# A change to a kernel

A Trainium2 kernel in Tile for eight cores. Each change is traced through the code before it is run; then its result is given, and at the end why.

## The reference

~~~python
import numpy as np
import jax
import jax.numpy as jnp
def _softmax(x, axis=-1):
    return jax.nn.softmax(x, axis=axis)
def _gelu(x):
    return jax.nn.gelu(x, approximate=True)
def _silu(x):
    return jax.nn.silu(x)
def _sigmoid(x):
    return jax.nn.sigmoid(x)
def _layernorm(x, axis=-1, eps=1e-05):
    m = jnp.mean(x, axis=axis, keepdims=True)
    v = jnp.var(x, axis=axis, keepdims=True)
    return (x - m) / jnp.sqrt(v + eps)
def _scatter_add(tgt, idx, src, axis=0):
    return tgt.at[idx].add(src)
def _segment_sum(src, seg, n):
    return jax.ops.segment_sum(src, seg, n)
kernel_name = 'mk_sandwich_d1_jaxref_r4_a9b903'
def setup_float32(seed: int=0):
    np.random.seed(seed)
    _w = jnp.asarray
    def _L0_attn_setup():
        import jax, jax.numpy as jnp
        import numpy as np
        N_HEADS = 16
        WINDOW = 64
        GLOBAL_IDX = np.array([0])
        def _global_local_mask(seq_len):
            i = jnp.arange(seq_len)[:, None]
            j = jnp.arange(seq_len)[None, :]
            g = jnp.asarray(GLOBAL_IDX)
            row_global = jnp.isin(jnp.arange(seq_len), g)
            allowed = (jnp.abs(i - j) <= WINDOW) | row_global[:, None] | row_global[None, :]
            return allowed
        key = jax.random.key(0)
        ks = jax.random.split(key, 9)
        B, S, D = (1, 512, 256)
        w = 0.02
        return {'x': jax.random.normal(ks[0], (B, S, D), jnp.float32), 'Wq': jax.random.normal(ks[1], (D, D), jnp.float32) * w, 'bq': jnp.zeros((D,), jnp.float32), 'Wk': jax.random.normal(ks[2], (D, D), jnp.float32) * w, 'bk': jnp.zeros((D,), jnp.float32), 'Wv': jax.random.normal(ks[3], (D, D), jnp.float32) * w, 'bv': jnp.zeros((D,), jnp.float32), 'Wo': jax.random.normal(ks[4], (D, D), jnp.float32) * w, 'bo': jnp.zeros((D,), jnp.float32)}
    _L0_attn_in = _L0_attn_setup()
    def _L0_ffn_setup():
        import jax, jax.numpy as jnp
        import numpy as np
        B, N, D = (4, 512, 256)
        SPARSITY = 0.01
        key = jax.random.key(0)
        k1, k2, k3 = jax.random.split(key, 3)
        x = jax.random.normal(k1, (B, N, D), dtype=jnp.float32)
        spatial = jax.random.normal(k2, (D, D), dtype=jnp.float32) * 0.02
        freq = jnp.fft.fft(spatial, axis=-1)
        k = int(D * SPARSITY)
        mag = jnp.abs(freq)
        kth = jax.lax.top_k(mag, k)[0][:, -1:]
        w_sparse = jnp.where(mag >= kth, freq, 0.0 + 0j)
        bias = jax.random.normal(k3, (D,), dtype=jnp.float32) * 0.01
        return {'x': x, 'w_freq_real': jnp.real(w_sparse).astype(jnp.float32), 'w_freq_imag': jnp.imag(w_sparse).astype(jnp.float32), 'bias': bias}
    _L0_ffn_in = _L0_ffn_setup()
    _d = {'L0_attn_x': _L0_attn_in['x'], 'L0_attn_Wq': _L0_attn_in['Wq'], 'L0_attn_bq': _L0_attn_in['bq'], 'L0_attn_Wk': _L0_attn_in['Wk'], 'L0_attn_bk': _L0_attn_in['bk'], 'L0_attn_Wv': _L0_attn_in['Wv'], 'L0_attn_bv': _L0_attn_in['bv'], 'L0_attn_Wo': _L0_attn_in['Wo'], 'L0_attn_bo': _L0_attn_in['bo'], 'L0_ffn_w_freq_real': _L0_ffn_in['w_freq_real'], 'L0_ffn_w_freq_imag': _L0_ffn_in['w_freq_imag'], 'L0_ffn_bias': _L0_ffn_in['bias']}
    _x0 = _d['L0_attn_x']
    _d['L0_attn_x'] = jax.random.normal(jax.random.fold_in(jax.random.key(0), 1), (1, 4096, 256), dtype=_x0.dtype)
    del _x0
    return _d
def reference_float32(L0_attn_x, L0_attn_Wq, L0_attn_bq, L0_attn_Wk, L0_attn_bk, L0_attn_Wv, L0_attn_bv, L0_attn_Wo, L0_attn_bo, L0_ffn_w_freq_real, L0_ffn_w_freq_imag, L0_ffn_bias):
    def _L0_attn_ref(x, Wq, bq, Wk, bk, Wv, bv, Wo, bo):
        import jax, jax.numpy as jnp
        import numpy as np
        N_HEADS = 16
        WINDOW = 64
        GLOBAL_IDX = np.array([0])
        def _global_local_mask(seq_len):
            i = jnp.arange(seq_len)[:, None]
            j = jnp.arange(seq_len)[None, :]
            g = jnp.asarray(GLOBAL_IDX)
            row_global = jnp.isin(jnp.arange(seq_len), g)
            allowed = (jnp.abs(i - j) <= WINDOW) | row_global[:, None] | row_global[None, :]
            return allowed
        B, S, D = x.shape
        H = N_HEADS
        Dh = D // H
        scale = Dh ** (-0.5)
        q = (x @ Wq + bq).reshape(B, S, H, Dh)
        k = (x @ Wk + bk).reshape(B, S, H, Dh)
        v = (x @ Wv + bv).reshape(B, S, H, Dh)
        scores = jnp.einsum('bqhd,bkhd->bhqk', q, k) * scale
        allowed = _global_local_mask(S)
        scores = jnp.where(allowed[None, None], scores, -jnp.inf)
        attn = jax.nn.softmax(scores, axis=-1)
        out = jnp.einsum('bhqk,bkhd->bqhd', attn, v).reshape(B, S, D)
        return out @ Wo + bo
    def _L0_ffn_ref(x, w_freq_real, w_freq_imag, bias):
        import jax, jax.numpy as jnp
        import numpy as np
        B, N, D = (4, 512, 256)
        SPARSITY = 0.01
        w = jax.lax.complex(w_freq_real, w_freq_imag)
        x_freq = jnp.fft.fft(x, axis=-1)
        y_freq = jnp.einsum('bnd,do->bno', x_freq, w)
        y = jnp.real(jnp.fft.ifft(y_freq, axis=-1))
        return y + bias
    x = L0_attn_x
    x = x + _layernorm(_L0_attn_ref(_layernorm(x, axis=-1), L0_attn_Wq, L0_attn_bq, L0_attn_Wk, L0_attn_bk, L0_attn_Wv, L0_attn_bv, L0_attn_Wo, L0_attn_bo), axis=-1)
    x = x + _layernorm(_L0_ffn_ref(_layernorm(x, axis=-1), L0_ffn_w_freq_real, L0_ffn_w_freq_imag, L0_ffn_bias), axis=-1)
    return x
_drawn_inputs = setup_float32
def setup_float32(seed=0):
    import zlib
    import numpy as np
    out = dict(_drawn_inputs(seed))
    spreads = {'L0_attn_bq': (0.0, 0.8),
     'L0_attn_bk': (0.0, 0.8),
     'L0_attn_bv': (0.0, 0.1),
     'L0_attn_bo': (0.0, 0.1)}
    factors = {'L0_attn_Wq': 7.05, 'L0_attn_Wk': 6.71, 'L0_ffn_bias': 7.063}
    for name, (base, spread) in spreads.items():
        noise = np.random.default_rng([zlib.crc32(name.encode()), seed]).standard_normal(out[name].shape)
        drawn = base * np.exp(spread * noise) if base else spread * noise
        out[name] = jnp.asarray(drawn.astype(out[name].dtype))
    for name, factor in factors.items():
        out[name] = (out[name] * factor).astype(out[name].dtype)
    return out
def setup_inputs():
    return {k: jnp.asarray(v).astype(jnp.bfloat16) for k, v in setup_float32(0).items()}
def reference(**inputs):
    out = reference_float32(**{k: v.astype(jnp.float32) for k, v in inputs.items()})
    return jax.tree.map(lambda v: v.astype(jnp.bfloat16), out)
~~~

## The kernel

This version passes the check below. Parts that the changes do not touch are left out, as marked.

~~~python
import numpy as np
import ml_dtypes
import concourse.bass as bass
import concourse.tile as tile
from concourse import mybir
from concourse.libnrt import PhysicalAddress
from concourse.replica_groups import get_dma_mask_from_physical, logical_to_physical_core_id
F32 = mybir.dt.float32
BF = mybir.dt.bfloat16
I32 = mybir.dt.int32
OP = mybir.AluOpType
AF = mybir.ActivationFunctionType
AX = mybir.AxisListType
ENG = mybir.EngineType
D = 256
H = 16
EPS = 1e-5
SCALE = 0.25
VSCALE = 2.0**-20
REC_LIMIT = 1e36
def input_shard_spec():
    return {}
def _bf(a):
    return np.ascontiguousarray(a.astype(ml_dtypes.bfloat16))
def _consts():
    p = np.arange(128)
    kk = (p % 64)[:, None]
    f = np.arange(64)[None, :]
    mask_l = (f >= kk).astype(np.float32)
    mask_r = (f <= kk).astype(np.float32)
    ident = np.eye(128, dtype=np.float32)
    hm = np.zeros((128, 2, 16), np.float32)
    for c in range(2):
        hm[p, c, c * 8 + p // 16] = 1.0
    sel = np.zeros((128, 16), np.float32)
    sel[p, p % 16] = 1.0
    dmask = np.zeros((128, 256), np.float32)
    for h in range(16):
        dmask[h, 16 * h : 16 * h + 16] = 1.0
    ob = np.zeros((128, 32), np.float32)
    ob[0:64, 0:16] = 1.0
    ob[64:128, 16:32] = 1.0
    e0 = np.zeros((128, 512), np.float32)
    e0[0, :] = 1.0
    cb = np.concatenate(
        [ident, mask_l, mask_r, hm.reshape(128, 32), sel, dmask, ob, e0], axis=1
    )
    evn = ((p % 32) < 16).astype(np.float32)[:, None]
    cf = np.concatenate([evn, 1.0 - evn], axis=1)
    tab = np.ones((8, 128, 12), np.float32)
    tab[0, :, 0] = 0.0
    tab[0, 0, 1] = 0.0
# ... lines 53 to 64 left out
    dft = dft.reshape(4, 2, 128, 256).transpose(0, 2, 1, 3)
    eye16 = np.zeros((128, 16), np.float32)
    eye16[p % 16 == p, :] = np.eye(16, dtype=np.float32)
    cf = np.concatenate([np.repeat(cf[None], 8, 0), tab, np.repeat(eye16[None], 8, 0)], axis=2)
    cf = np.ascontiguousarray(cf, np.float32).view(ml_dtypes.bfloat16)
    cb = np.repeat(_bf(cb)[None], 8, 0)
    cb = np.ascontiguousarray(np.concatenate([cf, cb], axis=2))
    r, c = np.arange(128)[:, None], np.arange(256)[None, :]
    band = (c - r >= 0) & (c - r <= 128)
    sm = np.stack([band & (c > 64), band, band & (c < 192)], axis=1)
    return cb, cf.shape[2], _bf(dft), _bf(np.where(sm, 0.0, -1e30))
class _Rec:
    def __init__(self, real, ready):
        self.real = real
        self.ops = []
        self.merge = True
        self.ready = ready
        self.boost = 0.0
        self.live = False
        self.rel = 0.0
    def engine(self, name):
        rec = self
        class _E:
            def __getattr__(self, meth):
                def call(*a, **k):
                    if rec.live:
                        return getattr(rec.real[name], meth)(*a, **k)
                    rec.add(name, meth, a, k)
                return call
        return _E()
    def brk(self):
        self.merge = False
    @staticmethod
    def region(ap):
        sz = mybir.dt.size(ap.dtype) // 2 if hasattr(mybir.dt, "size") else (2 if ap.dtype == F32 else 1)
        (ps, pn), rest = ap.ap[0], ap.ap[1:]
        p0 = ap.offset // ps
        off = ap.offset % ps if ps else ap.offset
        idx = np.array([off], np.int64)
        for st, n in rest:
            if st == 0 or n == 1:
                continue
            idx = (idx[:, None] + (np.arange(n) * st)[None, :]).ravel()
        if sz == 2:
            idx = np.concatenate([idx * 2, idx * 2 + 1])
        if "PSUM" in str(ap.space):
            idx = np.unique(idx // 1024)
        return ap.tensor.name, p0 // 16, (p0 + pn + 15) // 16, idx
    @staticmethod
    def is_ap(v):
        return hasattr(v, "start_partition") and hasattr(v, "ap")
    def cost(self, eng, meth, out, a, k):
        n = int(np.prod(out.shape[1:]))
        psum = "PSUM" in str(out.space) or any(self.is_ap(v) and "PSUM" in str(v.space) for v in a)
        if eng == "PE":
            if out.shape[0] <= 64 and n > 16:
                return n * 0.19 + 2
            return n * 0.5 + 20
# ... lines 123 to 150 left out
    def add(self, eng, meth, a, k):
        aps = [v for v in a if self.is_ap(v)]
        outs = []
        if "out" in k:
            outs.append(k["out"])
            ins_ = aps
        else:
            outs.append(aps[0])
            ins_ = aps[1:]
        if "accum_out" in k:
            outs.append(k["accum_out"])
        ins_ = ins_ + [v for n, v in k.items() if n not in ("out", "accum_out") and self.is_ap(v)]
        real = self.real[eng]
        dur = self.cost(eng, meth, outs[0], a, k)
        cols = 0.0
        if eng == "PE":
            mv = k["rhs"] if "rhs" in k else ins_[-1]
            cols = int(np.prod(mv.shape[1:])) * mv.shape[0] / 128.0
        self.put(eng, lambda: getattr(real, meth)(*a, **k), ins_, outs, dur, cols=cols)
    def put(self, eng, fn, reads, writes, dur, lat=None, cols=0.0):
        rd = [self.region(v) for v in reads]
        wr = [self.region(v) for v in writes]
        last = self.ops[-1] if self.ops else None
        if eng == "PE" and self.merge and last is not None and last["eng"] == "PE" and last["wr"][0][0] == wr[0][0] and last["tag"] == wr[0][0]:
            last["fns"].append(fn)
            last["rd"] += rd
            last["wr"] += wr
            last["dur"] += dur
            last["cols"] += cols
        else:
            self.ops.append(dict(eng=eng, fns=[fn], rd=rd, wr=wr, dur=dur + (40 if eng == "PE" else 0), lat=lat, tag=wr[0][0] if wr else None, boost=self.boost, cols=cols, rel=self.rel))
        self.merge = True
    def deps(self):
        wmap, readers = {}, {}
        W = 16384
        for i, o in enumerate(self.ops):
            d = set()
            for nm, a, b, idx in o["rd"]:
                m = wmap.get(nm)
                if m is not None:
                    d.update(np.unique(m[a:b][:, idx]).tolist())
            for nm, a, b, idx in o["rd"]:
# ... lines 193 to 210 left out
            o["dep"] = d
            o["r0"] = max([o["rel"]] + [self.ready.get(nm, 0.0) for nm, *_ in o["rd"]])
    def schedule(self):
        self.deps()
        ops = self.ops
        n = len(ops)
        succ = [[] for _ in range(n)]
        for i, o in enumerate(ops):
            for j in o["dep"]:
                succ[j].append(i)
        HOP = {"PE": 200.0, "ACT": 150.0, "DVE": 140.0, "Pool": 150.0}
        def hop(i, j):
            if ops[i]["lat"] is not None:
                return ops[i]["lat"]
            if ops[i]["eng"] == "PE" and ops[j]["eng"] == "PE":
                return 0.0
            return HOP[ops[i]["eng"]]
        cp = [0.0] * n
        for i in range(n - 1, -1, -1):
            cp[i] = ops[i]["dur"] + max([0.0] + [hop(i, j) + cp[j] for j in succ[i]])
        prio = [cp[i] + ops[i]["boost"] for i in range(n)]
        left = [len(o["dep"]) for o in ops]
        rdy = [o["r0"] for o in ops]
        free = {e: 6400.0 if e == "Pool" else 0.0 for e in HOP}
        avail = {e: [] for e in HOP}
        for i in range(n):
            if left[i] == 0:
                avail[ops[i]["eng"]].append(i)
        order = []
        while len(order) < n:
            best = None
            for e, lst in avail.items():
                if not lst:
                    continue
                t = max(free[e], min(rdy[i] for i in lst))
                if best is None or t < best[0]:
                    best = (t, e)
            t, e = best
            i = max((i for i in avail[e] if rdy[i] <= t + 1e-6), key=lambda i: (prio[i], -i))
            avail[e].remove(i)
            free[e] = t + ops[i]["dur"]
            ops[i]["t"] = t
            order.append(i)
            for j in succ[i]:
                rdy[j] = max(rdy[j], free[e] + hop(i, j))
                left[j] -= 1
                if left[j] == 0:
                    avail[ops[j]["eng"]].append(j)
        self.span = max(free.values())
        return order
    def issue(self):
        for i in self.schedule():
            for f in self.ops[i]["fns"]:
                f()
def kernel(tc, ins, outs):
    nc = tc.nc
    SR, GR = nc.scalar, nc.gpsimd
    out = outs[0].rearrange("o s d -> (o s) d")
    x = ins["L0_attn_x"].rearrange("o s d -> (o s) d")
    cb_np, ncf, dft_np, sm_np = _consts()
    cb_d = nc.inline_tensor(cb_np, name="k_cb")
# ... lines 272 to 276 left out
    ):
        bigs = [pm.tile([128, 2, 512], F32, name=f"big{i}") for i in range(2)]
        ms = {n: pm.tile([128, 512], F32, name="m_" + n) for n in ("uv", "po", "py", "pt")}
# ... lines 280 to 282 left out
        def big(name):
            nbig[0] += 1
            return bigs[nbig[0] % 2][:]
        def ps(name, tag, shape, dt=F32):
            v = ms[tag][:] if tag in ("uv", "po", "py", "pt") else ms[tag]
            if dt == BF:
                v = v.bitcast(BF)
            f = int(np.prod(shape[1:]))
            v = v[0 : shape[0], 0:f]
            if len(shape) == 3:
                v = v.rearrange("p (a b) -> p a b", a=shape[1])
            elif len(shape) == 4:
                v = v.rearrange("p (a b c) -> p a b c", a=shape[1], b=shape[2])
            return v
        ntile = [0]
        live_tiles = {}
        def wkt(shape, dt, name):
            if rec_.live:
                if name not in live_tiles:
                    live_tiles[name] = sb.tile(list(shape), dt, name="live_" + name)
                return live_tiles[name]
            ntile[0] += 1
            return sb.tile(list(shape), dt, name=f"{name}_{ntile[0]}")
        pid = nc.sync.partition_id()
        xmA = sb.tile([128, 2, 256], BF, name="xmA")
        xmB = sb.tile([128, 2, 256], BF, name="xmB")
        xm = [xmB[:, 0, :], xmB[:, 1, :], xmA[:, 0, :], xmA[:, 1, :]]
        xh = sb.tile([128, 256], BF, name="xh")
        x0 = sb.tile([1, 256], BF, name="x0")
        cbt = sb.tile([128, cb_np.shape[2]], BF, name="cb")
        cft = cbt[:, 0:ncf].bitcast(F32)
        cf = cft[:, 0:2]
        tab = cft[:, 2:24]
        eye16 = cft[0:16, 24:40]
        cb = cbt[:, ncf:]
        dft = sb.tile([128, 2, 2, 256], BF, name="dft")
        dfn = sb.tile([128, 2, 256], BF, name="dfn")
        cen = sb.tile([128, 2, 256], BF, name="cen")
        w4 = {n: sb.tile([128, 2, 256], BF, name=n) for n in ("Wq", "Wk", "Wv", "Wo", "wr", "wi")}
        rows = sb.tile([128, 4, 256], BF, name="rows")
        BO = sb.tile([128, 256], BF, name="BO")
        BI = sb.tile([128, 256], BF, name="BI")
        BIB = sb.tile([128, 256], BF, name="BIB")
        PG = sb.tile([128, 512], BF, name="PG")
        V0B = sb.tile([128, 256], BF, name="V0B")
        VB = sb.tile([128, 10, 8, 32], BF, name="VB")
        R0 = sb.tile([16, 8, 130], F32, name="R0")
        def wload(eng, n, key):
            eng.dma_start(w4[n][:], ins[key].rearrange("(c p) n -> p c n", p=128))
        KB = 1000.0
# ... lines 333 to 336 left out
        V, S, G, T = (rec_.engine(e) for e in ("DVE", "ACT", "Pool", "PE"))
        ready[V0B[:].tensor.name] = 6500.0
        xv = lambda st, n: x[bass.ds(st, n), :]
        zt = sb.tile([128, 256], BF, name="zt")
        nc.vector.memset(zt[:].bitcast(F32), 0.0)
        nc.vector.memset(rows[:].bitcast(F32), 0.0)
        wload(SR, "Wk", "L0_attn_Wk")
# ... lines 344 to 354 left out
        GR.dma_start(x0[:], x[0:1, :])
        for i, n in enumerate(("attn_bq", "attn_bv", "attn_bo", "ffn_bias")):
            GR.dma_start(rows[0:1, i, :], ins["L0_" + n].rearrange("(o n) -> o n", o=1))
        GR.dma_start(dfn[:], dft_d[2])
# ... lines 359 to 362 left out
        for t_ in (BO, BI):
            G.memset(t_[:].bitcast(F32), 0.0)
        ident = cb[:, 0:128]
        mask_l = cb[:, 128:192]
        mask_r = cb[:, 192:256]
        hm = cb[:, 256:288].rearrange("p (c h) -> p c h", c=2)
        sel = cb[:, 288:304]
        dmask = cb[:, 304:560]
        ob = cb[:, 560:592]
        e0 = cb[:, 592:1104]
        eps = sb.tile([128, 1], F32, name="eps")
        V.memset(eps[:], EPS)
        xn = sb.tile([128, 5, 256], BF, name="xn")
        xn0 = sb.tile([1, 256], BF, name="xn0")
        xnT = sb.tile([128, 2, 642], BF, name="xnT")
        QE = sb.tile([128, 2, 512], BF, name="QE")
        QO = sb.tile([128, 2, 512], BF, name="QO")
        KP = sb.tile([128, 2, 640], BF, name="KP")
        VP = sb.tile([128, 10, 128], BF, name="VP")
        OB = sb.tile([128, 10, 32], BF, name="OB")
        Q0B = sb.tile([128, 2, 16], BF, name="Q0B")
        K0B = sb.tile([128, 2, 16], BF, name="K0B")
        PT = sb.tile([128, 8, 1536], BF, name="PT")
        woc = sb.tile([128, 2, 256], BF, name="woc")
        Mw = sb.tile([128, 2, 256], BF, name="Mw")
        part = sb.tile([16, 130], F32, name="part")
        recv = sb.tile([128, 4, 8, 256], BF, name="recv")
        res = [sb.tile([128, 256], BF, name=f"res{t}") for t in range(4)]
        A0 = sb.tile([128, 2], F32, name="A0")
        fl = sb.tile([1, 8], F32, name="fl")
        FL = sb.tile([1, 8, 8], F32, name="FL")
        bad = sb.tile([1, 1], I32, name="bad")
        V.memset(fl[:], 0.0)
        srcs = {t: (xm[t], xn[:, t, :], 128) for t in range(4)}
        srcs[4] = (xh[:], xn[:, 4, :], 128)
        srcs[5] = (x0[:], xn0[:], 1)
        def warm(n, cols, rel):
            for i in range(n):
                rec_.brk()
                rec_.rel = rel + i * (cols * 0.8 + 5.0)
                T.matmul(ps("warm", "uv", (128, cols)), lhsT=zt[:, 0:128], rhs=zt[:, 0:cols], start=True, stop=True, skip_group_check=True)
            rec_.rel = 0.0
            rec_.brk()
        def ln0(group, name):
            for t in group:
                src, dst, pp = srcs[t]
                st = wkt([128, 6], F32, "st")
                mv = wkt([128, 2], F32, "lmv")
                lg = wkt([128, 1], F32, "llg")
                rr = wkt([128, 1], F32, "lrr")
                V.bn_stats(st[0:pp, :], src)
                V.bn_aggr(mv[0:pp, :], st[0:pp, :])
                S.activation(lg[0:pp, :], mv[0:pp, 1:2], AF.Ln, bias=eps[0:pp, :])
                S.activation(rr[0:pp, :], lg[0:pp, :], AF.Exp, scale=-0.5)
                V.tensor_scalar(dst, src, mv[0:pp, 0:1], rr[0:pp, :], op0=OP.subtract, op1=OP.mult)
        def stage(t):
            halo = t == 3
            src = [t] + ([4] if halo else [])
            pT = [ps("pT", "pt", (128, 2, 128), BF), ps("pT", "py", (128, 2, 128), BF)]
            for i, s in enumerate(src):
                for c in range(2):
                    T.transpose(pT[i][:, c, :], xn[:, s, 128 * c : 128 * c + 128], ident)
            c0 = 64 + 128 * t
            V.tensor_copy(xnT[:, :, c0 : c0 + 128], pT[0])
# ... lines 427 to 430 left out
            pk = ps("pk", "po", (128, 2, kn))
            pq = ps("pq", "uv", (128, 2, 128))
            for c in range(2):
                cs = slice(128 * c, 128 * c + 128)
                for kt in range(2):
                    T.matmul(pq[:, c, :], lhsT=w4["Wq"][:, kt, cs], rhs=xnT[:, kt, c0 : c0 + 128], start=kt == 0, stop=False)
                T.matmul(pq[:, c, :], lhsT=rows[:, 0, cs], rhs=e0[:, 0:128], start=False, stop=True)
            for c in range(2):
                cs = slice(128 * c, 128 * c + 128)
                for kt in range(2):
                    T.matmul(pk[:, c, :], lhsT=w4["Wk"][:, kt, cs], rhs=xnT[:, kt, k0 : k0 + kn], start=kt == 0, stop=kt == 1)
            q0 = 128 * t
            qc = wkt([128, 2, 128], BF, "qc")
            S.copy(qc[:], pq)
            V.tensor_scalar(QE[:, :, q0 : q0 + 128], qc[:], cf[:, 0:1], None, op0=OP.mult)
            V.tensor_scalar(QO[:, :, q0 : q0 + 128], qc[:], cf[:, 1:2], None, op0=OP.mult)
            if t in (3, 1):
                S.copy(KP[:, :, k0 : k0 + kn], pk)
            else:
                V.tensor_copy(KP[:, :, k0 : k0 + kn], pk)
        def trans0():
            px = ps("px", "py", (128, 2, 2), BF)
            for c in range(2):
                T.transpose(px[:, c, 0:1], xn0[:, 128 * c : 128 * c + 128], cb[0:1, 0:1])
            V.tensor_copy(xnT[:, :, 640], px[:, :, 0])
        wv = w4["Wv"][:].rearrange("p c (g e d) -> p c g e d", e=2, d=16)
        def vproj(b0, name):
            p4 = ps("pv4", "py", (128, 512))
            p1 = ps("pv1", "pt", (128, 128))
            for j in range(5):
# ... lines 461 to 465 left out
                for kt in range(2):
                    for e in range(2):
                        T.matmul(
# ... lines 469 to 472 left out
                            stop=kt == 1,
                            skip_group_check=True,
                        )
            if b0 == 5:
# ... lines 477 to 485 left out
        def token0():
            qk0 = ps("qk0", "pt", (128, 2, 2))
            for c in range(2):
                cs = slice(128 * c, 128 * c + 128)
                for j, wn in enumerate(("Wq", "Wk")):
                    for kt in range(2):
                        T.matmul(qk0[:, c, j : j + 1], lhsT=w4[wn][:, kt, cs], rhs=xnT[:, kt, 640:641], start=kt == 0, stop=(kt == 1 and j == 1))
                    if j == 0:
                        T.matmul(qk0[:, c, 0:1], lhsT=rows[:, 0, cs], rhs=e0[:, 0:1], start=False, stop=True)
            qk0s = sb.tile([128, 2, 2], BF, name="qk0s")
            V.tensor_copy(qk0s[:], qk0[:])
            G.tensor_tensor(Q0B[:], hm, qk0s[:, :, 0:1].broadcast_to((128, 2, 16)), OP.mult)
            G.tensor_tensor(K0B[:], hm, qk0s[:, :, 1:2].broadcast_to((128, 2, 16)), OP.mult)
            x0r = sb.tile([128, 2, 16], BF, name="x0r")
            G.tensor_copy(x0r[:], xnT[:, :, 640:641].broadcast_to((128, 2, 16)))
            pv0 = ps("pv0", "pt", (16, 256))
            for kt in range(2):
                T.matmul(pv0[:], lhsT=x0r[:, kt, :], rhs=w4["Wv"][:, kt, :], start=kt == 0, stop=kt == 1)
            V.scalar_tensor_tensor(V0B[0:16, :], pv0[:], VSCALE, dmask[0:16, :], op0=OP.mult, op1=OP.mult)
            G.tensor_tensor(OB[:], ob.unsqueeze(1).broadcast_to((128, 10, 32)), tab[:, 0:10].unsqueeze(2).broadcast_to((128, 10, 32)), OP.mult)
        def pgl(q0):
            pg = ps("pg", "py", (16, 256))
            k = 0
            for c in range(2):
                for QX in (QE, QO):
                    T.matmul(pg[:], lhsT=K0B[:, c, :], rhs=QX[:, c, q0 : q0 + 256], start=k == 0, stop=k == 3)
                    k += 1
            S.activation(PG[0:16, q0 : q0 + 256], pg[:], AF.Exp, scale=SCALE)
        slot = [0, 192, 576, 960, 1344]
        units = [(4, 0), (4, 1)] + [(s, i) for s in (3, 2, 1) for i in range(4)] + [(0, 0), (0, 1)]
        NU = len(units)
        upsum = {}
        PTe = PT[:].rearrange("p (c g) f -> p g c f", c=2)
        def scores(k):
            s, i = units[k]
            u = big("u")
            upsum[k] = u
            if s in (0, 4):
                parts = [(0, 0, 0, 64), (1, 64, 0, 128)] if s == 0 else [(8, 0, 384, 128), (9, 128, 448, 64)]
                todo = [(192 * c + off, c, b, q0, n) for c in range(2) for b, off, q0, n in parts]
                gp = i
            else:
                c, gp = i // 2, i % 2
                todo = [(192 * j, c, 2 * s + j, 64 * (2 * s + j) - 128, 192) for j in range(2)]
            for off, c, b, q0, n in todo:
                for g2 in range(2):
                    g = 2 * gp + g2
                    rs = slice(32 * g, 32 * g + 32)
                    for e, QX in enumerate((QE, QO)):
                        T.matmul(
                            u[64 * e : 64 * e + 64, g2, off : off + n],
                            lhsT=KP[rs, c, 64 * b : 64 * b + 64],
                            rhs=QX[rs, c, q0 : q0 + n],
                            start=True,
                            stop=True,
                            skip_group_check=True,
                        )
        def expo(k):
            s, i = units[k]
            u = upsum[k]
            if s in (0, 4):
                dst = PTe[:, 2 * i : 2 * i + 2, :, slot[s] : slot[s] + 192]
                S.activation(dst, u[:, :, 0:384].rearrange("p g (c f) -> p g c f", c=2), AF.Exp, scale=SCALE)
            else:
                pr = 2 * i
                S.activation(PT[:, pr : pr + 2, slot[s] : slot[s] + 384], u[:, :, 0:384], AF.Exp, scale=SCALE)
        def mask(k):
            s, i = units[k]
            if s in (0, 4):
                m = mask_r if s == 0 else mask_l
                mb = m.unsqueeze(1).unsqueeze(1).broadcast_to((128, 2, 2, 64))
                a0 = PTe[:, 2 * i : 2 * i + 2, :, slot[s] : slot[s] + 64]
                a1 = PTe[:, 2 * i : 2 * i + 2, :, slot[s] + 128 : slot[s] + 192]
                V.tensor_tensor(a0, a0, mb, OP.mult)
                G.tensor_tensor(a1, a1, mb, OP.mult)
            else:
                pr = 2 * i
                pv4 = PT[:, pr : pr + 2, slot[s] : slot[s] + 384].rearrange("p g (j f) -> p g j f", j=2)
                mb = lambda m: m.unsqueeze(1).unsqueeze(1).broadcast_to((128, 2, 2, 64))
                V.tensor_tensor(pv4[:, :, :, 0:64], pv4[:, :, :, 0:64], mb(mask_l), OP.mult)
                G.tensor_tensor(pv4[:, :, :, 128:192], pv4[:, :, :, 128:192], mb(mask_r), OP.mult)
        def ptloc(b, pr, f0, n):
            s, j = b // 2, b % 2
            if s == 0:
                off = (f0 - 128) if j == 0 else 64 + (f0 - 64)
            elif s == 4:
                off = f0 if j == 0 else 128 + f0
            else:
                off = 192 * j + f0
            return PT[:, pr, slot[s] + off : slot[s] + off + n]
        uvp = {}
        def pv_tile(t):
            uv = ps("uv", "uv" if t else "uv0", (128, 2, 2, 128))
            uvp[t] = uv
            plan = [(2 * t, 128, 64, 0), (2 * t + 1, 64, 128, 0), (2 * t + 2, 0, 128, 0), (2 * t + 3, 0, 64, 64)]
            for c in range(2):
                for w in range(2):
                    lh = V0B if w == 0 else dmask
                    T.matmul(uv[:, w, c, :], lhsT=lh[:, 128 * c : 128 * c + 128], rhs=PG[:, 128 * t : 128 * t + 128], start=(c == 0 and w == 0), stop=False, skip_group_check=True)
            for c in range(2):
                rec_.brk()
                for i, (b, f0, n, o) in enumerate(plan):
                    for w in range(2):
                        for g in range(4):
                            pr = 4 * c + g
                            gs = slice(32 * g, 32 * g + 32)
                            lh = VB[:, b, pr, :] if w == 0 else OB[:, b, :]
                            T.matmul(uv[gs, w, c, o : o + n], lhsT=lh, rhs=ptloc(b, pr, f0, n), start=False, stop=(i == 3), skip_group_check=True)
        def prep():
            for c in range(2):
                st = wkt([128, 6], F32, "wst")
                mv = wkt([128, 2], F32, "wmv")
                V.bn_stats(st[:], w4["Wo"][:, c, :])
                V.bn_aggr(mv[:], st[:])
                V.tensor_scalar(woc[:, c, :], w4["Wo"][:, c, :], mv[:, 0:1], None, op0=OP.subtract)
                rec_.brk()
            bcol = ps("bcol", "po", (128, 2, 3))
            for c in range(2):
                for k in range(3):
                    T.matmul(bcol[:, c, k : k + 1], lhsT=rows[:, 1 + k, 128 * c : 128 * c + 128], rhs=e0[:, 0:1], start=True, stop=True)
            bcs = sb.tile([128, 2, 3], BF, name="bcs")
            V.tensor_copy(bcs[:], bcol)
            pbb = ps("pbb", "po", (1, 2, 256))
            for c in range(2):
                T.matmul(pbb[:, 0, :], lhsT=bcs[:, c, 0:1], rhs=woc[:, c, :], start=c == 0, stop=False)
            for c in range(2):
                T.matmul(pbb[:, 0, :], lhsT=bcs[:, c, 1:2], rhs=cen[:, c, :], start=False, stop=c == 1)
            for c in range(2):
                T.matmul(pbb[:, 1, :], lhsT=bcs[:, c, 2:3], rhs=cen[:, c, :], start=c == 0, stop=c == 1)
            S.copy(BO[0:1, :], pbb[:, 0, :])
            S.copy(BI[0:1, :], pbb[:, 1, :])
            pbi = ps("pbi", "po", (128, 256))
            T.matmul(pbi, lhsT=e0[:, 0:128], rhs=BI[:], start=True, stop=True)
            S.copy(BIB[:], pbi)
        def prep_m():
            PQ = sb.tile([128, 2, 2, 256], BF, name="PQ")
            for oc in range(2):
                os_ = slice(128 * oc, 128 * oc + 128)
                pp = bigs[oc][:, 0, :].rearrange("p (a f) -> p a f", a=2)
                for which, terms in enumerate(((("wr", dft[:, 0]), ("wi", dft[:, 1])), (("wi", dft[:, 0]), ("wr", dfn[:])))):
                    k = 0
                    for wn, fm in terms:
                        for dc in range(2):
                            T.matmul(pp[:, which, :], lhsT=w4[wn][:, dc, os_], rhs=fm[:, dc, :], start=k == 0, stop=k == 3)
                            k += 1
                    rec_.brk()
                S.activation(PQ[:, oc, :, :], pp, AF.Copy, scale=1.0 / 256.0)
            for mc in range(2):
                ms_ = slice(128 * mc, 128 * mc + 128)
                pm_ = bigs[mc][:, 1, 0:256]
                k = 0
                for w, fm in ((0, dft[:, 0]), (1, dfn[:])):
                    for oc in range(2):
                        T.matmul(pm_, lhsT=PQ[:, oc, w, ms_], rhs=fm[:, oc, :], start=k == 0, stop=k == 3)
                        k += 1
                V.tensor_copy(Mw[:, mc, :], pm_)
        def row0_partial():
# ... lines 643 to 645 left out
            mx = sb.tile([16, 1], F32, name="mx0")
            V.reduce_max(part[:, 128:129], ps0[:], axis=AX.X)
            G.tensor_scalar(mx[:], part[:, 128:129], -SCALE, 0.0, op0=OP.mult, op1=OP.add)
            P0 = sb.tile([16, 512], BF, name="P0")
# ... lines 650 to 654 left out
            P0T = sb.tile([128, 4, 16], BF, name="P0T")
# ... lines 656 to 662 left out
        def row0_combine():
            gm = sb.tile([16, 1], F32, name="gm")
            V.reduce_max(gm[:], R0[:, :, 128], axis=AX.X)
            dd = sb.tile([16, 8], F32, name="dd")
            V.tensor_scalar(dd[:], R0[:, :, 128], gm[:], None, op0=OP.subtract)
            ww = sb.tile([16, 8], F32, name="ww")
            S.activation(ww[:], dd[:], AF.Exp, scale=SCALE)
            sw = sb.tile([16, 8], F32, name="sw")
            tot = sb.tile([16, 1], F32, name="tot")
# ... lines 672 to 674 left out
            wn = sb.tile([16, 8], F32, name="wn")
            V.tensor_scalar(wn[:], ww[:], tot[:], None, op0=OP.mult)
            dg = sb.tile([16, 8, 16], BF, name="dg")
# ... lines 678 to 682 left out
            yb = sb.tile([128, 2, 16], BF, name="yb")
# ... lines 684 to 687 left out
            om = sb.tile([16, 256], BF, name="om")
# ... lines 689 to 694 left out
        dmask_one = sb.tile([128, 1], BF, name="ones1")
        V.memset(dmask_one[:], 1.0)
        def rstd(var, name, sgn, bias=None):
            lg = wkt([128, 1], F32, name + "l")
            r = wkt([128, 1], F32, name + "r")
            S.activation(lg[:], var, AF.Ln, bias=eps[:] if bias is None else bias)
            S.activation(r[:], lg[:], AF.Exp, scale=sgn)
            return r
        def bnst(src, name):
            st = wkt([128, 6], F32, name + "s")
            mv = wkt([128, 2], F32, name + "m")
            V.bn_stats(st[:], src)
            V.bn_aggr(mv[:], st[:])
            return mv
        goods = []
        def post(t):
            uv = uvp[t]
            lr = wkt([128, 2, 2, 128], F32, "lr")
            ls, rec = lr[:, 0], lr[:, 1]
            S.activation(ls, uv[:, 1, :, :], AF.Ln, scale=VSCALE)
            S.activation(rec, ls, AF.Exp, scale=-1.0)
            AT = wkt([128, 2, 128], BF, "AT")
            V.tensor_tensor(AT[:], uv[:, 0, :, :], rec, OP.mult)
            if t == 0:
                V.scalar_tensor_tensor(AT[:, :, 0], AT[:, :, 0], tab[:, 11:12], A0[:], op0=OP.mult, op1=OP.add)
            rec_.brk()
            goods.append(lr)
            tail(AT, xm[t], res[t][:], "" if t else "0")
        def tail(AT, xsrc, dst, sx):
# ... lines 724 to 737 left out
            XT = wkt([128, 2, 128], BF, "XT")
            S.copy(XT[:], pt[:, 0:2, :])
            py = ps("py", "py" + sx, (128, 256))
# ... lines 741 to 750 left out
        def flag_send():
            pf = ps("pf", "po", (1, 512))
            for i, g in enumerate(goods):
                hi = g[:].rearrange("p a b c -> p (a b c)").bitcast(BF).rearrange("p (f k) -> p f k", k=2)[:, :, 1]
                T.matmul(pf, lhsT=dmask_one[:], rhs=hi, start=i == 0, stop=i == len(goods) - 1)
                rec_.brk()
            gd = wkt([1, 512], F32, "gd")
            V.tensor_scalar(gd[:], pf, REC_LIMIT, None, op0=OP.is_le)
            V.tensor_reduce(fl[:, 0:1], gd[:], axis=AX.X, op=OP.min)
            rec_.put("Pool", lambda: cc.remote_dma_broadcast_einops(FL[:], fl[:], remote_sem=cc.sems[5], repeat="R p f -> S p R f"), [fl[:]], [FL[:]], 100.0, lat=2500.0)
        def flag_recv():
            rec_.put("Pool", lambda: cc.wait_inc(cc.sems[5], 16, acquire=[FL[:]]), [], [FL[:]], 60.0)
            fm = wkt([1, 1], F32, "fm")
            V.tensor_reduce(fm[:], FL[:, :, 0], axis=AX.X, op=OP.min)
            V.tensor_scalar(bad[:], fm[:], 0.5, None, op0=OP.is_lt)
        def slow():
            rec_.live = True
            xA = sb.tile([128, 2, 4224], BF, name="s_xA")
            kA = sb.tile([128, 2, 4224], BF, name="s_kA")
            vA = sb.tile([128, 33, 256], BF, name="s_vA")
            sm = sb.tile([128, 3, 256], BF, name="s_sm")
# ... lines 772 to 797 left out
            for i in range(32):
# ... lines 799 to 814 left out
                U = ps("U", "py", (128, 256))
                for g in range(4):
# ... lines 817 to 829 left out
                    P = wkt([128, 4, 256], BF, f"s_P{g % 2}")
# ... lines 831 to 837 left out
                    PX = wkt([128, 8, 128], BF, "s_PX")
# ... lines 839 to 844 left out
                S.activation(ef[:], ef[:], AF.Exp, scale=SCALE)
                V.tensor_scalar(ev[:], ef[:], 1.0 / VSCALE, None, op0=OP.mult)
                V.tensor_tensor(su[:], su[:], ef[:], OP.add)
                V.reciprocal(su[:], su[:])
                eT = ps("eT", "pt", (16, 128), BF)
                T.transpose(eT, ev[:], ident)
                eS = wkt([16, 128], BF, "s_eT")
                V.tensor_copy(eS[:], eT)
                Ug = ps("Ug", "uv", (128, 256))
                T.matmul(Ug, lhsT=eS[:], rhs=V0B[0:16, :], start=True, stop=True)
                Us = wkt([128, 256], F32, "s_U")
                S.copy(Us[:], U)
                V.tensor_tensor(Us[:], Us[:], Ug, OP.add)
                Ub = wkt([128, 256], BF, "s_Ub")
                V.tensor_tensor(Ub[:].rearrange("p (h d) -> p h d", d=16), Us[:].rearrange("p (h d) -> p h d", d=16), su[:].unsqueeze(2).broadcast_to((128, 16, 16)), OP.mult)
                aT = ps("aT", "pt", (128, 2, 128), BF)
                for c in range(2):
                    T.transpose(aT[:, c, :], Ub[:, 128 * c : 128 * c + 128], ident)
                AT = wkt([128, 2, 128], BF, "s_AT")
                V.tensor_copy(AT[:], aT)
                if i == 0:
                    V.scalar_tensor_tensor(AT[:, :, 0], AT[:, :, 0], tab[:, 11:12], A0[:], op0=OP.mult, op1=OP.add)
                xt = wkt([128, 256], BF, "s_xt")
                nc.gpsimd.dma_start(xt[:], x[128 * i : 128 * i + 128, :])
# ... lines 869 to 871 left out
        def phys(arm, r):
            base = arm.logical - arm.logical % 8
            return PhysicalAddress.from_phys(logical_to_physical_core_id(base + r, arm.node_id_4), node_id=arm.node_id_4)
        def mask_of(a, b):
            return get_dma_mask_from_physical(a.phys, b.phys)
        ov = out.rearrange("(c t p) d -> t p c d", c=8, t=4)
        def gather(ts):
            def go():
                for arm in tc.SwitchCoreId([ENG.Pool, ENG.SP], n=128):
                    me = arm.logical % 8
                    dst = phys(arm, 0)
                    if me == 0:
                        n = sum(bin(mask_of(phys(arm, r), dst)).count("1") for r in range(1, 8))
                        for t in ts:
                            cc.wait_inc(cc.sems[t], n, acquire=[recv[:, t]])
                        for t in ts:
                            nc.sync.dma_start(ov[t][:, 0:1], res[t][:].unsqueeze(1))
                            nc.sync.dma_start(ov[t][:, 1:8], recv[:, t, 1:8])
                    else:
                        for t in ts:
                            cc.remote_dma(recv[:, t, me, :], res[t][:], remote_sem=cc.sems[t], pid=dst.pnc, routing_id=dst.rid, dma_engine_mask=mask_of(arm.pa, dst))
            rec_.put("Pool", go, [res[t][:] for t in ts], [recv[:, t] for t in ts], 700.0)
        groups = [list(range(8))]
        with (
            tc.collective(replica_groups=groups, shared_outs=[R0[:], recv[:], FL[:]], sems=6) as cc,
            tc.manual_schedule(engines={ENG.PE, ENG.DVE, ENG.Activation, ENG.Pool}),
        ):
            def unit(k):
                scores(k)
                expo(k)
                mask(k)
            warm(18, 256, 800.0)
            warm(6, 256, 5300.0)
            prep_m()
            ln0((3, 4), "lA")
            stage(3)
            ln0((2, 5), "lB")
            unit(0)
            unit(1)
            stage(2)
# ... lines 912 to 920 left out
            for k in range(6, 10):
                unit(k)
            row0_partial()
            vproj(0, "B")
            pgl(0)
            rec_.put("Pool", lambda: cc.remote_dma_broadcast_einops(R0[:], part[:], remote_sem=cc.sems[4], repeat="R p f -> S p R f"), [part[:]], [R0[:]], 100.0, lat=2500.0)
            prep()
            pv_tile(3)
            post(3)
            for k in range(10, 14):
                unit(k)
            pv_tile(2)
            post(2)
            unit(14)
            unit(15)
            rec_.put("Pool", lambda: cc.wait_inc(cc.sems[4], 16, acquire=[R0[:]]), [], [R0[:]], 60.0)
            row0_combine()
            gather((3,))
            gather((2,))
            pv_tile(1)
            post(1)
            warm(6, 256, 36000.0)
            pv_tile(0)
            post(0)
            flag_send()
            flag_recv()
            gather((1,))
            gather((0,))
            rec_.issue()
        fv = nc.values_load(bad[0:1, 0:1], engines=[ENG.PE, ENG.DVE, ENG.Activation, ENG.Pool])
        with tc.If(fv != 0):
            slow()
~~~

## The check

Each version is built for the chip and then run in the instruction-level simulator with its race detector on. The run must end, and the outputs must be finite and agree with the reference within bounds. A version can fail by a data race, a semaphore race, a deadlock, NaN or inf, wrong values, a read of memory that it has not written, or a refusal by the build. The simulator fills memory that was never written with NaN and refuses most reads of bytes that still belong to an earlier tile. Tile gives a tile its slot at its first write; tiles of one tag take their slots in the order in which the code first writes them, while other ready work may be reordered; a deadlock over slots is found when the kernel is built.

## Change 1, to the kernel above

~~~diff
--- before.py
+++ after.py
@@ -26,14 +26,15 @@
     p = np.arange(128)
     kk = (p % 64)[:, None]
     f = np.arange(64)[None, :]
-    mask_l = (f >= kk).astype(np.float32)
-    mask_r = (f <= kk).astype(np.float32)
+    mask_l = np.where(f >= kk, 0.0, -1e30).astype(np.float32)
+    mask_r = np.where(f <= kk, 0.0, -1e30).astype(np.float32)
     ident = np.eye(128, dtype=np.float32)
     hm = np.zeros((128, 2, 16), np.float32)
     for c in range(2):
         hm[p, c, c * 8 + p // 16] = 1.0
     sel = np.zeros((128, 16), np.float32)
-    sel[p, p % 16] = 1.0
+    sel[:, 0] = (p % 32) < 16
+    sel[:, 1] = (p % 32) >= 16
     dmask = np.zeros((128, 256), np.float32)
     for h in range(16):
         dmask[h, 16 * h : 16 * h + 16] = 1.0
@@ -73,6 +74,19 @@
     band = (c - r >= 0) & (c - r <= 128)
     sm = np.stack([band & (c > 64), band, band & (c < 192)], axis=1)
     return cb, cf.shape[2], _bf(dft), _bf(np.where(sm, 0.0, -1e30))
+ORDER = (
+    5, 7, 6, 8, 9, 10, 11, 12, 13, 14, 15, 16, 17, 18, 19, 20, 21, 22, 23, 63, 24, 42, 25, 64, 43, 65, 35, 68, 44, 47, 66, 32, 45, 67, 69, 26, 46, 27,
+    70, 28, 48, 29, 52, 87, 1, 71, 30, 49, 31, 0, 92, 4, 50, 112, 54, 72, 57, 51, 3, 2, 77, 88, 93, 53, 59, 33, 78, 89, 61, 55, 79, 60, 56, 34, 58,
+    163, 94, 166, 81, 85, 36, 95, 164, 62, 86, 83, 82, 165, 105, 90, 96, 37, 80, 109, 106, 129, 91, 107, 84, 108, 110, 167, 38, 131, 168, 111, 135,
+    39, 113, 40, 136, 114, 75, 41, 116, 76, 121, 115, 122, 73, 120, 117, 124, 118, 119, 74, 99, 128, 123, 100, 145, 97, 125, 146, 127, 176, 126, 98,
+    103, 147, 148, 130, 101, 132, 104, 154, 134, 133, 149, 102, 139, 150, 156, 153, 155, 151, 157, 137, 152, 159, 158, 140, 169, 177, 162, 170, 138,
+    171, 143, 173, 172, 141, 144, 178, 142, 207, 246, 247, 248, 179, 174, 249, 160, 208, 250, 205, 251, 252, 180, 253, 211, 175, 254, 181, 206, 182,
+    212, 213, 183, 214, 161, 184, 215, 185, 209, 186, 216, 187, 217, 244, 189, 210, 218, 188, 190, 245, 219, 263, 220, 264, 193, 191, 195, 221, 194,
+    265, 222, 223, 192, 224, 266, 242, 196, 267, 255, 226, 243, 197, 225, 297, 256, 268, 228, 257, 298, 198, 227, 258, 199, 299, 230, 200, 231, 232,
+    259, 201, 202, 300, 203, 260, 204, 261, 301, 269, 302, 229, 303, 270, 304, 233, 271, 289, 234, 239, 272, 240, 241, 305, 290, 273, 291, 274, 292,
+    293, 306, 235, 276, 275, 307, 236, 324, 308, 294, 277, 278, 295, 309, 296, 280, 325, 279, 237, 281, 282, 311, 310, 326, 327, 313, 283, 314, 312,
+    238, 315, 284, 316, 262, 318, 285, 317, 328, 286, 287, 319, 288, 320, 329, 334, 321, 322, 323, 330, 335, 331, 332, 333,
+)
 class _Rec:
     def __init__(self, real, ready):
         self.real = real
@@ -166,6 +180,8 @@
         if eng == "PE":
             mv = k["rhs"] if "rhs" in k else ins_[-1]
             cols = int(np.prod(mv.shape[1:])) * mv.shape[0] / 128.0
+            if outs[0].shape[0] in (32, 64):
+                cols *= outs[0].shape[0] / 128.0
         self.put(eng, lambda: getattr(real, meth)(*a, **k), ins_, outs, dur, cols=cols)
     def put(self, eng, fn, reads, writes, dur, lat=None, cols=0.0):
         rd = [self.region(v) for v in reads]
@@ -259,7 +275,7 @@
         self.span = max(free.values())
         return order
     def issue(self):
-        for i in self.schedule():
+        for i in ORDER:
             for f in self.ops[i]["fns"]:
                 f()
 def kernel(tc, ins, outs):
@@ -396,11 +412,11 @@
         srcs = {t: (xm[t], xn[:, t, :], 128) for t in range(4)}
         srcs[4] = (xh[:], xn[:, 4, :], 128)
         srcs[5] = (x0[:], xn0[:], 1)
-        def warm(n, cols, rel):
+        def warm(n, cols, rel, bank="uv"):
             for i in range(n):
                 rec_.brk()
                 rec_.rel = rel + i * (cols * 0.8 + 5.0)
-                T.matmul(ps("warm", "uv", (128, cols)), lhsT=zt[:, 0:128], rhs=zt[:, 0:cols], start=True, stop=True, skip_group_check=True)
+                T.matmul(ps("warm", bank, (128, cols)), lhsT=zt[:, 0:128], rhs=zt[:, 0:cols], start=True, stop=True, skip_group_check=True)
             rec_.rel = 0.0
             rec_.brk()
         def ln0(group, name):
@@ -443,7 +459,10 @@
             qc = wkt([128, 2, 128], BF, "qc")
             S.copy(qc[:], pq)
             V.tensor_scalar(QE[:, :, q0 : q0 + 128], qc[:], cf[:, 0:1], None, op0=OP.mult)
-            V.tensor_scalar(QO[:, :, q0 : q0 + 128], qc[:], cf[:, 1:2], None, op0=OP.mult)
+            if t == 3:
+                V.tensor_scalar(QO[:, :, q0 : q0 + 128], qc[:], cf[:, 1:2], None, op0=OP.mult)
+            else:
+                G.tensor_tensor(QO[:, :, q0 : q0 + 128], qc[:], sel[:, 1:2].unsqueeze(1).broadcast_to((128, 2, 128)), OP.mult)
             if t in (3, 1):
                 S.copy(KP[:, :, k0 : k0 + kn], pk)
             else:
@@ -527,7 +546,7 @@
             else:
                 c, gp = i // 2, i % 2
                 todo = [(192 * j, c, 2 * s + j, 64 * (2 * s + j) - 128, 192) for j in range(2)]
-            for off, c, b, q0, n in todo:
+            for ti, (off, c, b, q0, n) in enumerate(todo):
                 for g2 in range(2):
                     g = 2 * gp + g2
                     rs = slice(32 * g, 32 * g + 32)
@@ -536,10 +555,20 @@
                             u[64 * e : 64 * e + 64, g2, off : off + n],
                             lhsT=KP[rs, c, 64 * b : 64 * b + 64],
                             rhs=QX[rs, c, q0 : q0 + n],
-                            start=True,
-                            stop=True,
+                            start=ti == 0,
+                            stop=False,
                             skip_group_check=True,
                         )
+            if s == 0:
+                mb = mask_r.unsqueeze(1).broadcast_to((128, 2, 64))
+            elif s == 4:
+                mb = mask_l.unsqueeze(1).broadcast_to((128, 2, 64))
+            else:
+                mb = cb[:, 128:256].rearrange("p (a f) -> p a f", a=2)
+            mb = mb.unsqueeze(1).broadcast_to((128, 2, 2, 64))
+            for g2 in range(2):
+                uo = u[:, g2, 0:384].rearrange("p (j a f) -> p j a f", j=2, a=3)[:, :, 0:3:2, :]
+                T.matmul(uo, lhsT=ident, rhs=mb, start=False, stop=True, skip_group_check=True)
         def expo(k):
             s, i = units[k]
             u = upsum[k]
@@ -549,21 +578,6 @@
             else:
                 pr = 2 * i
                 S.activation(PT[:, pr : pr + 2, slot[s] : slot[s] + 384], u[:, :, 0:384], AF.Exp, scale=SCALE)
-        def mask(k):
-            s, i = units[k]
-            if s in (0, 4):
-                m = mask_r if s == 0 else mask_l
-                mb = m.unsqueeze(1).unsqueeze(1).broadcast_to((128, 2, 2, 64))
-                a0 = PTe[:, 2 * i : 2 * i + 2, :, slot[s] : slot[s] + 64]
-                a1 = PTe[:, 2 * i : 2 * i + 2, :, slot[s] + 128 : slot[s] + 192]
-                V.tensor_tensor(a0, a0, mb, OP.mult)
-                G.tensor_tensor(a1, a1, mb, OP.mult)
-            else:
-                pr = 2 * i
-                pv4 = PT[:, pr : pr + 2, slot[s] : slot[s] + 384].rearrange("p g (j f) -> p g j f", j=2)
-                mb = lambda m: m.unsqueeze(1).unsqueeze(1).broadcast_to((128, 2, 2, 64))
-                V.tensor_tensor(pv4[:, :, :, 0:64], pv4[:, :, :, 0:64], mb(mask_l), OP.mult)
-                G.tensor_tensor(pv4[:, :, :, 128:192], pv4[:, :, :, 128:192], mb(mask_r), OP.mult)
         def ptloc(b, pr, f0, n):
             s, j = b // 2, b % 2
             if s == 0:
@@ -899,7 +913,6 @@
             def unit(k):
                 scores(k)
                 expo(k)
-                mask(k)
             warm(18, 256, 800.0)
             warm(6, 256, 5300.0)
             prep_m()
@@ -927,10 +940,12 @@
             prep()
             pv_tile(3)
             post(3)
+            warm(3, 256, 26000.0, "py")
             for k in range(10, 14):
                 unit(k)
             pv_tile(2)
             post(2)
+            warm(3, 256, 29000.0, "py")
             unit(14)
             unit(15)
             rec_.put("Pool", lambda: cc.wait_inc(cc.sems[4], 16, acquire=[R0[:]]), [], [R0[:]], 60.0)
@@ -939,7 +954,7 @@
             gather((2,))
             pv_tile(1)
             post(1)
-            warm(6, 256, 36000.0)
+            warm(8, 256, 34000.0)
             pv_tile(0)
             post(0)
             flag_send()
~~~

### Trace

1. The hunks in order.
- `_consts`: `mask_l`/`mask_r` become 0/-1e30, and `sel` columns 0 and 1 become `(p % 32) < 16` and `(p % 32) >= 16` (`cb` keeps its width).
- A fixed `ORDER` of op numbers is added, and `issue` walks it instead of `self.schedule()`.
- `cols` is scaled for 32/64-row outputs.
- `warm` takes a bank. Two batches of three go to `py`, and the `uv` batch grows from 6 to 8.
- `stage`: `QO` moves to Pool for t other than 3, reading `sel[:, 1:2]`.
- `scores`: `start=ti == 0`, `stop=False`, plus a mask matmul per `g2` into the `big` banks.
- `mask(k)` and its call are removed.

2. Do the accumulation bits work? `u` is [128, 2, 512] F32, so each `g2` is one 2 KiB bank. The loop is todo, then g2, then e. At `ti == 0` each (g2, e) issues one starting matmul on partitions 64e..64e+63, which are two whole quadrants. The Trainium skill's PSUM page says such a matmul clears the bits of that bank on those quadrants only. Unit (3,0): columns 0:192 with start, then 192:384 without it. Their bits are clear, so the write overwrites. Unit (0,0): columns 0:64 start, then 64:192, 192:256 and 256:384 overwrite. The ranges are disjoint, so every column holds one score and a set bit.

3. Does the mask matmul hit the right columns? `uo` views 0:384 as (j 2, a 3, f 64) and takes a = 0, 2: columns 0:64, 128:192, 192:256, 320:384. For s in 1..3, `cb[:, 128:256]` gives `mask_l` for a=0 and `mask_r` for a=2, as the old `pv4[:, :, :, 0:64]` and `128:192` did. For s=0 both are `mask_r`, and for s=4 both are `mask_l`, at slot and slot+128 for each c. The old code used the same places.

The moving shape is 2·2·64 = 256 columns, and `ident` is 128x128 bf16 in SBUF, so the operands are legal. `start=False` meets set bits and adds 0 or -1e30.

4. Can the values go bad? `ident` zeros times -1e30 give -0, and the sum stays near -1e30 in fp32. `expo` computes exp(0.25 · -1e30) = 0, the old product with 0. No inf arises, since 1e30 fits bf16 and fp32.

5. Do row tiles collide in a bank? Bank `g2` of a unit receives only row tile 32g with g = 2gp+g2. The mask matmul uses all 128 rows, so it overlaps that row group rather than running as a sibling tile, and matmuls complete in program order. The page's hazard concerns different row tiles of one tiling mode.

6. `QO` on Pool: `qc` and `sel` are SBUF bf16. (p%32)>=16 equals `1.0 - evn`, so the values match `cf[:, 1:2]`. No PSUM operand reaches Pool. Is the old `sel` (p%16 selector) read elsewhere? No printed line reads it. Parts of `row0_partial` and `row0_combine` are left out, so this stays unknown.

7. Does `ORDER` number the ops the code now records? Pool memsets take 0-4 (part of that area is left out), `eps` 5, `fl` 6, `ones1` 7, warms 8-25 and 26-31. `prep_m` is 32-41, `ln0((3,4))` 42-51, `stage(3)` 52-62 (its halo copies are left out), `ln0((2,5))` 63-72. Units 0 and 1 are 73-76, with the mask matmul merging into the scores op because it has the same tensor tag. `stage(2)` is 77-84. The list opens 5, 7, 6, 8..23, 63, which fits.

8. From the end: 335 and 334 are the gathers, 331-333 `flag_recv`, 324-330 `flag_send` (four matmuls, two Vector ops, one send). Then 300-323 `post(0)`, 297-299 `pv_tile(0)`, 289-296 eight warms, 266-288 `post(1)` (one op fewer), 263-265, gathers 261-262, `row0_combine` 247-260, wait 246, units 242-245, warms 239-241, `post(2)` 216-238, `pv_tile(2)` 213-215, units 205-212, warms 202-204, `post(3)` 179-201, `pv_tile(3)` 176-178, `prep` 163-175, R0 broadcast 162. The top index 335 agrees, and no group clashes with its neighbour.

9. Does the order break a dependency? Tile takes dependences from issue order, so a reader placed before its writer would be wrong.
- `big` reuse: 207, 208, 205, 206, 211, 212, 209, 210; then 244 after 212 and 242 after 210. Each exp precedes the next scores on its tile.
- 297 comes after 243 and 245, should `uv0` lie in a `big` bank.
- `uv`: 266 and 268 precede warm 289.
- `A0`: 260 precedes 303.
- `stage(2)`: 77, 78, 79, 81, 83, 82, 80, 84 is consistent.
- `pgl`: 160 writes `py`, 161 reads it, and no printed `py` writer falls between.

10. Do the new `py` warms overwrite a live result? 202-204 come after 201, the end of `post(3)`, but between 232 and 233 of `post(2)`; 239-241 fall between 234 and 235. Which number in `tail` is the `py` matmul and which its last reader depends on left-out lines. If `py` were live there, values would be wrong. The list has the shape of a dependency-respecting schedule, so a break is a possibility, not a finding.

11. Pool waits: the send 162 precedes wait 246. Gathers 261, 262 and 334 run before 330, but on cores 1-7 they only send, so core 0's waits are met. 335 follows 323, and 331 follows 330. No cycle appears. `flag_send` opens bank `po` at 324 and is read at 328. `post(1)`'s use of `po` is early in its tail (269 on), and 324 follows 275 and 276. `po0` is left out.

12. Removing `mask` removes no semaphore; Tile orders `pv_tile` after `expo` through `PT`. The `cols` edit feeds bookkeeping only.

13. Weighing: the accumulation and masks are right, and the printed numbering fits `ORDER` throughout. The riskiest new access is the `py` warms inside `post(2)`, with the hidden use of `sel` second; neither is shown broken. The riskiest printed access, the mask accumulation, is closed by `start=ti == 0` per bank and quadrant pair. The forecast is a pass.

Verdict before the run: it passes the check (chance of passing: 80 in 100).

### Result

The version passed the check.

## Why change 1 passed

A near version gave wrong values:

~~~text
AssertionError: relative error 2.735181e-01 > 2e-2
assert 0.2735181467935362 < 0.02
~~~

From that version to this one (the hunks that bear on the fault; 3 others are left out):

~~~diff
--- before.py
+++ after.py
@@ -534,5 +547,5 @@
                 c, gp = i // 2, i % 2
                 todo = [(192 * j, c, 2 * s + j, 64 * (2 * s + j) - 128, 192) for j in range(2)]
-            for off, c, b, q0, n in todo:
+            for ti, (off, c, b, q0, n) in enumerate(todo):
                 for g2 in range(2):
                     g = 2 * gp + g2
@@ -543,6 +556,6 @@
                             lhsT=KP[rs, c, 64 * b : 64 * b + 64],
                             rhs=QX[rs, c, q0 : q0 + n],
-                            start=True,
-                            stop=True,
+                            start=ti == 0,
+                            stop=False,
                             skip_group_check=True,
                         )
~~~

The deciding rule is the PSUM page's: `first_mm` clears the written-bits of the whole 2 KiB bank on the quadrants written. A matmul without it adds where a bit is set and overwrites where it is clear.

The added mask matmul, `T.matmul(uo, lhsT=ident, rhs=mb, start=False, ...)`, is correct only if every score column it covers still has its bit set. `start=ti == 0` ensures that. The first range clears the bank, and later ranges find clear bits, overwrite and set them.

The near version issued every score matmul with `start=True`. For s = 1 to 3, the j=1 matmul (192:384) cleared the bits of 0:192 in the same bank and quadrants. The mask matmul then replaced columns 0:64 and 128:192 with 0 or -30000 and added only at 192:256 and 320:384. For s = 0, only 256:384 kept its bits, so three of the four masked blocks lost their scores. Every kept key there got weight exp(0), which is finite and wrong: relative error 2.735181e-01 against 2e-2.

The mask constant does not explain it: exp of 0.25 · -30000 is 0, as for -1e30. `stop` has no effect on the chip by the same page. The near order was a computed schedule over `deps`; swapping only `ORDER` in was not run.

The trace in hindsight. The forecast was right. Step 2 decided it: start once per bank and quadrant pair, later ranges overwriting clear bits, and step 3 has the mask adding onto set ones.

Step 9 is false in "207, 208, 205, 206, 211, 212, 209, 210": in `ORDER` 211 precedes 206 and 244 precedes 210. Its conclusion stands, since 208 precedes 211, 206 precedes 209, 212 precedes 244 and 210 precedes 242.

Steps 6 and 10 rested on left-out lines: other readers of `sel`, and the `py` matmul in `tail`. Step 11's "`post(1)`'s use of `po` is early in its tail" was a guess. Its "Pool waits" is false as well: by default `cc.wait_inc` executes nothing and holds no engine; the core's later accesses to the `acquire=` buffers wait for the count. Its finding of no cycle stands. The pass shows only that none of these points did harm in the simulated run.

To carry over. When one matmul with `start=False` is added over the columns that several matmuls filled in a PSUM bank, check that of these only the first per bank and quadrant has `start=True`; a later one clears the bits of earlier columns, which are then overwritten instead of added to.
